# A change to a kernel

A Trainium2 kernel in Tile for eight cores. Each change is traced through the code before it is run; then its result is given, and at the end why.

## The inputs

From the reference program:

~~~python
kernel_name = 'mk_adj_preln_d2_adj_r2_cf1188'
~~~

The reference program's inputs, by name, type and shape, before any split over the cores:

~~~text
x: bfloat16 [2048, 512]
adj: bfloat16 [2048, 2048]
L1_gnn_W: bfloat16 [8, 512, 64]
L1_gnn_a1: bfloat16 [8, 64]
L1_gnn_a2: bfloat16 [8, 64]
L1_gnn_W1: bfloat16 [256, 512]
L1_gnn_b1: bfloat16 [256]
L1_gnn_W2: bfloat16 [128, 256]
L1_gnn_b2: bfloat16 [128]
L1_gnn_W3: bfloat16 [256, 128]
L1_gnn_b3: bfloat16 [256]
L1_gnn_W4: bfloat16 [512, 256]
L1_gnn_b4: bfloat16 [512]
~~~

## The kernel

This version passes the check below.

~~~python
import contextlib
from concourse.libnrt import PhysicalAddress, get_dma_mask_from_physical, logical_to_physical_core_id
from concourse import mybir
import concourse.bass as bass
BF = mybir.dt.bfloat16
F32 = mybir.dt.float32
ALU = mybir.AluOpType
AF = mybir.ActivationFunctionType
AX = mybir.AxisListType
GROUPS = [list(range(8))]
K1 = 8
K2 = 12
P1 = 7
BIG = 1e30
NWARM = 18
def input_shard_spec():
    return {}
def kernel(tc, ins, outs):
    nc = tc.nc
    V, A, P, T = nc.vector, nc.scalar, nc.gpsimd, nc.tensor
    x, adj = ins["x"], ins["adj"]
    out = outs[0]
    A.preload_act_table_set("natural_log_exp_and_others")
    def gather(dst, src, i):
        inc = cc.remote_dma_broadcast_einops(dst, src, remote_sem=cc.sems[i], repeat="R p f -> S p R f")
        cc.wait_inc(cc.sems[i], inc, acquire=[dst])
    with contextlib.ExitStack() as es:
        sb = es.enter_context(tc.sbuf_pool(name="sb", bufs=1))
        pt = es.enter_context(tc.psum_pool(name="pt", bufs=2))
        pm = es.enter_context(tc.psum_pool(name="pm", bufs=3))
        pa = es.enter_context(tc.psum_pool(name="pa", bufs=2))
        po = es.enter_context(tc.psum_pool(name="po", bufs=1))
        ident = sb.tile([128, 128], BF, name="ident")
        onesf = sb.tile([128, 128], BF, name="onesf")
        P.memset(onesf[:], 1.0)
        P.affine_select(ident[:], onesf[:], pattern=[[-1, 128]], compare_op=ALU.is_equal, fill=0.0,
                        base=0, channel_multiplier=1)
        stat = sb.tile([128, 8, 4], F32, name="stat")
        zf0 = sb.tile([128, 4096], BF, name="zf0")
        zf1 = sb.tile([128, 4096], BF, name="zf1")
        zf0c = [zf0[:, c * 2048:(c + 1) * 2048].rearrange("p (r f) -> p r f", r=8) for c in range(2)]
        dall = sb.tile([128, 8, 32], F32, name="dall")
        wst = [sb.tile([128, 8, 3, 2, 66], BF, name=f"wst{j}") for j in range(4)]
        cl = sb.tile([128, 8, 128], BF, name="cl")
        P.memset(cl[:], 0.0)
        P.memset(cl[32:33], 1.0)
        fin = [zf0[:].rearrange("p (r f) -> p r f", r=8), zf1[:].rearrange("p (r f) -> p r f", r=8)]
        cc = es.enter_context(tc.collective(replica_groups=GROUPS, sems=12,
                                            shared_outs=[stat[:], zf0[:], zf1[:], dall[:], cl[:], *(w[:] for w in wst)]))
        ET = mybir.EngineType
        es.enter_context(tc.manual_schedule(engines={ET.PE, ET.Activation, ET.DVE, ET.Pool}))
        zeros = sb.tile([128, 512], BF, name="zeros")
        V.memset(zeros[:], 0.0)
        epst = sb.tile([128, 1], F32, name="epst")
        V.memset(epst[:], 1e-5)
        rr = sb.tile([128, 8, 256], BF, name="rr")
        P.memset(rr[:], 0.0)
        P.tensor_scalar(rr[0:8], ident[0:8, 0:8].unsqueeze(2).to_broadcast([8, 8, 256]), -1.0, None, op0=ALU.mult)
        l0_cm = tc.sbuf_pool(name="l0", bufs=1)
        l0 = l0_cm.__enter__()
        row0 = nc.sync.partition_id() * 256
        arow = l0.tile([128, 2, 2048], BF, name="arow")
        acol = l0.tile([128, 16, 256], BF, name="acol")
        xo = sb.tile([128, 2, 512], BF, name="xo")
        xf = l0.tile([128, 16, 512], BF, name="xf")
        nc.sync.dma_start(out=xo[:], in_=x[bass.ds(row0, 256), :].rearrange("(t p) f -> p t f", p=128))
        for q in range(4):
            nc.sync.dma_start(out=arow[:, :, q * 512:(q + 1) * 512],
                              in_=adj[bass.ds(row0, 256), q * 512:(q + 1) * 512].rearrange("(t p) m -> p t m", p=128))
        for q in range(4):
            nc.sync.dma_start(out=acol[:, q * 4:(q + 1) * 4, :],
                              in_=adj[q * 512:(q + 1) * 512, bass.ds(row0, 256)].rearrange("(k p) n -> p k n", p=128))
        def load_x(lo, hi):
            nc.sync.dma_start(out=xf[:, lo:hi, :], in_=x[lo * 128:hi * 128, :].rearrange("(k p) f -> p k f", p=128))
        load_x(0, 4)
        load_x(4, 7)
        o1p = po.tile([128, 2, 256], F32, name="o1p", tag="o1p")
        def warm(n):
            for _ in range(n):
                T.matmul(o1p[:].rearrange("p a n -> p (a n)"), lhsT=zeros[:, 0:128], rhs=zeros[:], start=True, stop=False, skip_group_check=True)
        warm(8)
        st = sb.tile([128, 2, 6], F32, name="st")
        mv = sb.tile([128, 2, 2], F32, name="mv")
        for t in range(2):
            V.bn_stats(st[:, t, :], xo[:, t, :])
            V.bn_aggr(mv[:, t, :], st[:, t, :])
        vare = sb.tile([128, 2], F32, name="vare")
        nmean = sb.tile([128, 2], F32, name="nmean")
        V.tensor_scalar(vare[:], mv[:, :, 1], 1e-5, None, op0=ALU.add)
        sqv = sb.tile([128, 2], F32, name="sqv")
        V.tensor_scalar(nmean[:], mv[:, :, 0], -1.0, None, op0=ALU.mult)
        rsum = sb.tile([128, 2, 5], F32, name="rsum")
        V.memset(rsum[:, :, 4:5], 1.0)
        junk = l0.tile([128, 2, 512], BF, name="junk")
        at = sb.tile([128, 16, 256], BF, name="at")
        sp = l0.tile([128, 16, 256], BF, name="sp")
        rs = sb.tile([128, 2], F32, name="rs")
        tps = []
        degp = pm.tile([128, 2], F32, name="degp", tag="mm")
        T.matmul(degp[:], lhsT=zeros[:, 0:128], rhs=zeros[:, 0:2], start=True, stop=False, skip_group_check=True)
        def sum_cols(q):
            for k in range(q * 4, q * 4 + 4):
                for t in range(2):
                    T.matmul(degp[:, t:t + 1], lhsT=acol[:, k, t * 128:(t + 1) * 128], rhs=onesf[:, 0:1], start=False,
                             stop=k == 15, skip_group_check=True)
        def sum_rows(q):
            A.activation(junk[:, 0, :], arow[:, 0, q * 512:(q + 1) * 512], AF.Copy, scale=0.5, accum_out=rsum[:, 0, q:q + 1])
            V.tensor_scalar(junk[:, 1, :], arow[:, 1, q * 512:(q + 1) * 512], 0.5, 0.0, op0=ALU.mult, op1=ALU.add,
                            accum_out=rsum[:, 1, q:q + 1])
        def turn(q):
            tps.append(pt.tile([128, 4, 256], BF, name="tp", tag="tp"))
            for kk in range(4):
                for t in range(2):
                    k = q * 4 + kk
                    T.transpose(tps[q][:, kk, t * 128:(t + 1) * 128], arow[:, t, k * 128:(k + 1) * 128], ident[:])
        def keep(eng, q):
            (eng.copy if eng is A else eng.tensor_copy)(at[:, q * 4:(q + 1) * 4, :], tps[q][:])
        def add_s(q):
            V.tensor_tensor(sp[:, q * 4:(q + 1) * 4, :], at[:, q * 4:(q + 1) * 4, :], acol[:, q * 4:(q + 1) * 4, :], op=ALU.add)
        sum_rows(0)
        turn(0)
        keep(A, 0)
        sum_rows(1)
        turn(1)
        keep(V, 1)
        sum_rows(2)
        sum_rows(3)
        turn(2)
        sum_cols(0)
        sum_cols(1)
        turn(3)
        sum_cols(2)
        sum_cols(3)
        keep(A, 2)
        V.tensor_reduce(rs[:], rsum[:], axis=AX.X, op=ALU.add)
        A.activation(sqv[:], vare[:], AF.Ln)
        A.activation(sqv[:], sqv[:], AF.Exp, scale=0.5)
        keep(V, 3)
        add_s(0)
        warm(NWARM)
        deg = sb.tile([128, 2], F32, name="deg")
        qq_ = sb.tile([128, 2], F32, name="qq_")
        pay = sb.tile([128, 2, 2], F32, name="pay")
        dinv = sb.tile([128, 2], F32, name="dinv")
        dhal = sb.tile([128, 2], F32, name="dhal")
        V.scalar_tensor_tensor(deg[:], degp[:], 0.5, rs[:], op0=ALU.mult, op1=ALU.add)
        V.scalar_tensor_tensor(qq_[:], deg[:], 1e-30, vare[:], op0=ALU.max, op1=ALU.mult)
        add_s(1)
        A.activation(qq_[:], qq_[:], AF.Ln)
        A.activation(qq_[:], qq_[:], AF.Exp, scale=-0.5)
        V.scalar_tensor_tensor(pay[:, :, 0], deg[:], 0.0, qq_[:], op0=ALU.is_gt, op1=ALU.mult)
        V.tensor_mul(pay[:, :, 1], nmean[:], pay[:, :, 0])
        gather(stat[:], pay[:].rearrange("p t c -> p (t c)"), 0)
        for k in (7, 10, 13):
            V.tensor_copy(xf[:, k, 0:1], pay[:, 0, 0:1])
        add_s(2)
        load_x(7, 10)
        load_x(10, 13)
        load_x(13, 16)
        wsb = sb.tile([128, 4, 8, 64], BF, name="wsb")
        ab = sb.tile([128, 2, 512], BF, name="ab")
        w1 = sb.tile([128, 2, 512], BF, name="w1")
        w2 = sb.tile([128, 256], BF, name="w2")
        w3 = sb.tile([128, 2, 128], BF, name="w3")
        w4 = sb.tile([128, 4, 256], BF, name="w4")
        bb = sb.tile([128, 8], BF, name="bb")
        b4 = sb.tile([128, 512], BF, name="b4")
        for tl in (wsb[:, 0, 0, 0:1], wsb[:, 1, 0, 0:1], wsb[:, 2, 0, 0:1], wsb[:, 3, 0, 0:1], ab[:, 0, 0:1], ab[:, 1, 0:1],
                   w2[:, 0:1], w3[:, 0, 0:1]):
            P.tensor_copy(tl, pay[:, 0, 0:1])
        for kt in range(4):
            nc.sync.dma_start(out=wsb[:, kt], in_=ins["L1_gnn_W"][:, kt * 128:(kt + 1) * 128, :].rearrange("h p d -> p h d"))
        nc.sync.dma_start(out=ab[:, 0, :], in_=ins["L1_gnn_a1"][:, :].flatten().partition_broadcast(128))
        nc.sync.dma_start(out=ab[:, 1, :], in_=ins["L1_gnn_a2"][:, :].flatten().partition_broadcast(128))
        nc.sync.dma_start(out=w2[:], in_=ins["L1_gnn_W2"][:, :])
        nc.sync.dma_start(out=w3[:], in_=ins["L1_gnn_W3"][:, :].rearrange("(t p) f -> p t f", p=128))
        g = l0.tile([128, 16, 512], BF, name="g")
        for k in range(16):
            sc, bi = stat[:, k // 2, (k % 2) * 2:(k % 2) * 2 + 1], stat[:, k // 2, (k % 2) * 2 + 1:(k % 2) * 2 + 2]
            if k in (1, 3, 6, 8, 10, 12, 14):
                A.activation(g[:, k, :], xf[:, k, :], AF.Relu, bias=bi, scale=sc)
                continue
            eng = P if k == 15 else V
            eng.tensor_scalar(g[:, k, :], xf[:, k, :], sc, bi, op0=ALU.mult, op1=ALU.add)
            if k in (0, 2, 15):
                eng.tensor_scalar(g[:, k, :], g[:, k, :], 0.0, None, op0=ALU.max)
            elif k in (5, 9, 13):
                two = g[:, 4:6, :] if k == 5 else g[:, k - 2:k + 1:2, :]
                V.tensor_scalar(two, two, 0.0, None, op0=ALU.max)
            if k == 2:
                add_s(3)
        go = l0.tile([128, 2, 512], BF, name="go")
        V.tensor_mul(dinv[:], sqv[:], pay[:, :, 0])
        V.tensor_scalar(dhal[:], dinv[:], 0.5, None, op0=ALU.mult)
        for t in range(2):
            V.tensor_scalar(go[:, t, :], xo[:, t, :], pay[:, t, 0:1], pay[:, t, 1:2], op0=ALU.mult, op1=ALU.add)
            V.tensor_scalar(go[:, t, :], go[:, t, :], 0.0, dinv[:, t:t + 1], op0=ALU.max, op1=ALU.mult)
        wa = sb.tile([128, 4, 2, 8], BF, name="wa")
        wt = l0.tile([128, 4, 2, 8, 64], BF, name="wt")
        waf = sb.tile([128, 4, 2, 8], F32, name="waf")
        wrep = sb.tile([128, 4, 8, 128], BF, name="wrep")
        def make_wa(i, cs):
            for c in cs:
                (P if i else V).tensor_tensor(wt[:, c, i], wsb[:, c], ab[:, i, :].rearrange("p (h d) -> p h d", h=8), op=ALU.mult)
                V.tensor_reduce(waf[:, c, i, :], wt[:, c, i], axis=AX.X, op=ALU.add)
        zo = [l0.tile([128, 512], BF, name=f"zo{t}") for t in range(2)]
        zps = [pm.tile([128, 512], F32, name="zp", tag="mm") for t in range(2)]
        for t, k in [(t, k) for k in range(8) for t in range(2)] + [(t, k) for t in range(2) for k in range(8, 16)]:
            T.matmul(zps[t][:], lhsT=sp[:, k, t * 128:(t + 1) * 128], rhs=g[:, k, :], start=k == 0, stop=k == 15)
        for t in range(2):
            V.scalar_tensor_tensor(zo[t][:], zps[t][:], dhal[:, t:t + 1], go[:, t, :], op0=ALU.mult, op1=ALU.add)
            if t == 0:
                for c in range(2):
                    gather(zf0c[c], zo[0][:, c * 256:c * 256 + 256], 1 if c == 0 else 10)
            else:
                gather(fin[1], zo[1][:], 2)
                for tl in (w1[:, 0, 0:1], w4[:, 0, 0:1], bb[:, 0:1], bb[:, 2:3], bb[:, 3:4], b4[:, 0:1]):
                    P.tensor_copy(tl, zo[1][:, 0:1])
                nc.sync.dma_start(out=w1[:], in_=ins["L1_gnn_W1"][:, :].rearrange("(t p) f -> p t f", p=128))
                nc.sync.dma_start(out=b4[:], in_=ins["L1_gnn_b4"][:].partition_broadcast(128))
                nc.sync.dma_start(out=w4[:], in_=ins["L1_gnn_W4"][:, :].rearrange("(t p) f -> p t f", p=128))
                nc.sync.dma_start(out=bb[:, 0:2], in_=ins["L1_gnn_b1"][:].rearrange("(t p) -> p t", p=128))
                nc.sync.dma_start(out=bb[:, 2:3], in_=ins["L1_gnn_b2"][:].rearrange("(t p) -> p t", p=128))
                nc.sync.dma_start(out=bb[:, 3:5], in_=ins["L1_gnn_b3"][:].rearrange("(t p) -> p t", p=128))
            make_wa(0, (2 * t, 2 * t + 1))
        mask = sb.tile([128, 16, 256], BF, name="mask")
        mbias = sb.tile([128, 16 - K2, 256], BF, name="mbias")
        atg = at[:].rearrange("p (r t) n -> p t r n", t=2)
        V.tensor_copy(wa[:, :, 0], waf[:, :, 0])
        make_wa(1, range(4))
        P.tensor_copy(wrep[:], wa[:, :, 0, :].unsqueeze(3).to_broadcast([128, 4, 8, 128]))
        V.tensor_copy(wa[:, :, 1], waf[:, :, 1])
        P.tensor_scalar(mbias[:], atg[:, 1, K2 - 8:8], 0.0, -BIG, op0=ALU.is_le, op1=ALU.mult)
        P.tensor_scalar(mask[:].rearrange("p (t r) n -> p t r n", t=2), atg, 0.0, None, op0=ALU.is_gt)
        bf32 = sb.tile([128, 5], F32, name="bf32")
        w1t = sb.tile([128, 4, 256], BF, name="w1t")
        w2t = sb.tile([128, 2, 128], BF, name="w2t")
        w3t = sb.tile([128, 256], BF, name="w3t")
        w4t = sb.tile([128, 2, 512], BF, name="w4t")
        tp = pt.tile([128, 4, 128], BF, name="tp2", tag="tp")
        for c in range(2):
            T.transpose(tp[:, c, :], w2[:, c * 128:(c + 1) * 128], ident[:])
            T.transpose(tp[:, 2 + c, :], w3[:, c, :], ident[:])
        A.copy(w2t[:], tp[:, 0:2, :])
        A.copy(w3t[:], tp[:, 2:4, :].rearrange("p a b -> p (a b)"))
        st2 = sb.tile([128, 2, 6], F32, name="st2")
        mv2 = sb.tile([128, 2, 2], F32, name="mv2")
        rs2 = sb.tile([128, 2], F32, name="rs2")
        nb2 = sb.tile([128, 2], F32, name="nb2")
        h2 = sb.tile([128, 2, 512], BF, name="h2")
        h2t = sb.tile([128, 4, 256], BF, name="h2t")
        yps = [pm.tile([128, 512], F32, name="yp", tag="mm") for t in range(2)]
        for t in range(2):
            T.matmul(yps[t][:], lhsT=ident[:], rhs=xo[:, t, :], start=True, stop=False, skip_group_check=True)
        for c in range(2):
            for t in range(2):
                for r in range(8):
                    T.matmul(yps[t][:, c * 256:c * 256 + 256], lhsT=at[:, r * 2, t * 128:(t + 1) * 128], rhs=zf0c[c][:, r, :],
                             start=False, stop=False, skip_group_check=True)
        for t in range(2):
            for r in range(8):
                T.matmul(yps[t][:], lhsT=at[:, r * 2 + 1, t * 128:(t + 1) * 128], rhs=fin[1][:, r, :],
                         start=False, stop=r == 7, skip_group_check=True)
        l0_cm.__exit__(None, None, None)
        at_cm = tc.sbuf_pool(name="att", bufs=1)
        ap_ = at_cm.__enter__()
        wk_cm = tc.sbuf_pool(name="wk", bufs=2)
        wk = wk_cm.__enter__()
        dpt = pm.tile([128, 160], F32, name="dp", tag="mm")
        dp = dpt[:, 0:32].rearrange("p (t h) -> p t h", t=2)
        dtp = dpt[0:8, 32:160]
        rps, wps = {}, {}
        def make_d(t):
            for c in range(4):
                T.matmul(dp[:, t, :], lhsT=h2t[:, c, t * 128:(t + 1) * 128], rhs=wa[:, c].rearrange("p a h -> p (a h)"), start=c == 0, stop=c == 3)
        def make_r(j, ts=(0, 1)):
            if 0 in ts:
                rps[j] = pa.tile([128, 2, 256], F32, name="rp", tag="acc")
            n = slice(ts[0] * 128, ts[-1] * 128 + 128)
            for b in range(2):
                for c in range(4):
                    T.matmul(rps[j][:, b, n], lhsT=wrep[:, c, 2 * j + b, :], rhs=h2t[:, c, n], start=c == 0, stop=c == 3)
        def make_w(g, t):
            if t == 0:
                wps[g] = (pm if g else pt).tile([128, 2, 2, 2, 64], F32, name="wp", tag="mm" if g else "tp")
            for j in range(2):
                for c in range(4):
                    T.matmul(wps[g][:, j, t].rearrange("p a d -> p (a d)"), lhsT=h2t[:, c, t * 128:(t + 1) * 128],
                             rhs=wsb[:, c, g * 4 + j * 2:g * 4 + j * 2 + 2].rearrange("p h d -> p (h d)"), start=c == 0, stop=c == 3)
        def ln_stats(t):
            V.bn_stats(st2[:, t, :], yps[t][:])
            V.bn_aggr(mv2[:, t, :], st2[:, t, :])
            A.activation(rs2[:, t:t + 1], mv2[:, t, 1:2], AF.Ln, bias=epst[:, 0:1])
            A.activation(rs2[:, t:t + 1], rs2[:, t:t + 1], AF.Exp, scale=-0.5)
        def ln_rows(t):
            V.scalar_tensor_tensor(nb2[:, t:t + 1], mv2[:, t, 0:1], -1.0, rs2[:, t:t + 1], op0=ALU.mult, op1=ALU.mult)
            A.activation(h2[:, t, :], yps[t][:], AF.Relu, bias=nb2[:, t:t + 1], scale=rs2[:, t:t + 1])
        def ln_turn(t):
            hp = pt.tile([128, 4, 128], BF, name="tph", tag="tp")
            for c in range(4):
                T.transpose(hp[:, c, :], h2[:, t, c * 128:(c + 1) * 128], ident[:])
            V.tensor_copy(h2t[:, :, t * 128:(t + 1) * 128], hp[:])
        w1p = pa.tile([128, 4, 256], BF, name="w1p", tag="acc")
        w4p = pa.tile([128, 2, 512], BF, name="w4p", tag="acc")
        for c in range(4):
            for t in range(2):
                T.transpose(w1p[:, c, t * 128:(t + 1) * 128], w1[:, t, c * 128:(c + 1) * 128], ident[:])
        ln_stats(0)
        ln_rows(0)
        A.copy(w1t[:], w1p[:])
        V.bn_stats(st2[:, 1, :], yps[1][:])
        V.bn_aggr(mv2[:, 1, :], st2[:, 1, :])
        ln_turn(0)
        A.activation(rs2[:, 1:2], mv2[:, 1, 1:2], AF.Ln, bias=epst[:, 0:1])
        A.activation(rs2[:, 1:2], rs2[:, 1:2], AF.Exp, scale=-0.5)
        ln_rows(1)
        for c in range(2):
            for t in range(4):
                T.transpose(w4p[:, c, t * 128:(t + 1) * 128], w4[:, t, c * 128:(c + 1) * 128], ident[:])
        A.copy(w4t[:], w4p[:])
        make_d(0)
        make_w(0, 0)
        make_r(0, (0,))
        warm(4)
        ln_turn(1)
        make_d(1)
        for c in range(4):
            T.matmul(dtp, lhsT=wa[:, c, 1, :], rhs=h2t[:, c, 128:256], start=c == 0, stop=c == 3)
        clo = sb.tile([8, 128], BF, name="clo")
        dso = sb.tile([128, 2, 16], F32, name="dso")
        vo = sb.tile([128, 2, 8], F32, name="vo")
        co = sb.tile([128, 8], F32, name="co")
        rb = ap_.tile([128, 8, 256], BF, name="rb")
        c2 = ap_.tile([128, 16, 8, 2], BF, name="c2")
        negc = ap_.tile([128, 16, 8], F32, name="negc")
        who = ap_.tile([128, 4, 3, 2, 66], BF, name="who")
        def exp_r(j):
            A.activation(rb[:, 2 * j:2 * j + 2, :], rps[j][:], AF.Exp, scale=-0.8)
            V.tensor_copy(rr[32:33, 2 * j:2 * j + 2, :], rb[32:33, 2 * j:2 * j + 2, :])
        def send_w(j):
            vj = vo[:, :, j * 2:j * 2 + 2].unsqueeze(3)
            V.tensor_tensor(who[:, j, 0:2, :, 0:64], wps[j // 2][:, j % 2], vj.to_broadcast([128, 2, 2, 64]), op=ALU.mult)
            V.tensor_tensor(who[:, j, 2], who[:, j, 1], co[:, j * 2:j * 2 + 2].unsqueeze(2).to_broadcast([128, 2, 66]), op=ALU.mult)
            gather(wst[j][:].rearrange("p r t h d -> p r (t h d)"), who[:, j].rearrange("p t h d -> p (t h d)"), 4 + j)
        V.tensor_copy(dso[:], dp)
        gather(dall[:], dso[:].rearrange("p t h -> p (t h)"), 3)
        V.tensor_scalar(vo[:], dso[:, :, 8:16], 60.0, -60.0, op0=ALU.min, op1=ALU.max)
        A.activation(vo[:], vo[:], AF.Exp, scale=0.2)
        A.activation(clo[:], dtp, AF.Exp, scale=0.8)
        gather(cl[0:8], clo[:], 11)
        A.activation(co[:], dso[:, 1, 8:16], AF.Exp, scale=0.8)
        for j in range(4):
            V.tensor_copy(who[:, j, 0:2, :, 64:66], vo[:, :, j * 2:j * 2 + 2].unsqueeze(3).to_broadcast([128, 2, 2, 2]))
        make_r(0, (1,))
        make_w(0, 1)
        send_w(0)
        exp_r(0)
        for t in range(2):
            A.activation(c2[:, t * 8:t * 8 + 8], dall[:, :, t * 16 + 8:t * 16 + 16].unsqueeze(3).to_broadcast([128, 8, 8, 2]), AF.Exp, scale=0.8)
        V.tensor_scalar(negc[:], c2[:, :, :, 0], -1.0, None, op0=ALU.mult)
        make_r(1)
        make_w(1, 0)
        make_w(1, 1)
        for t in range(2):
            T.matmul(yps[t][:], lhsT=ident[:], rhs=b4[:], start=False, stop=True, skip_group_check=True)
        enct = ap_.tile([128, 4, 256], BF, name="enct")
        accs, ens = {}, {}
        def head(h):
            j, b = h // 2, h % 2
            four = "p k (n two) -> p k n two"
            xd = wk.tile([128, K1, 256], BF, name="xd")
            xa = wk.tile([128, K2 - K1, 256], BF, name="xa")
            qd = wk.tile([128, P1, 256], BF, name="qd", bufs=4)
            qp = wk.tile([128, K2 - P1, 256], BF, name="qp", bufs=4)
            qa = wk.tile([128, 16 - K2, 256], BF, name="qa", bufs=4)
            V.tensor_tensor(xd[:].rearrange(four, two=2),
                            rb[:, h, :].unsqueeze(1).to_broadcast([128, K1, 256]).rearrange(four, two=2),
                            c2[:, 0:K1, h, :].unsqueeze(2).to_broadcast([128, K1, 128, 2]), op=ALU.max)
            if h < 2:
                send_w(h + 1)
            V.tensor_tensor(qd[:], xd[:, 0:P1], mask[:, 0:P1], op=ALU.mult)
            for k in range(K1, K2):
                A.activation(xa[:, k - K1, :], rb[:, h, :], AF.Relu, bias=negc[:, k, h:h + 1])
            P.tensor_tensor(qp[:, 0:K1 - P1], xd[:, P1:K1], mask[:, P1:K1], op=ALU.mult)
            P.tensor_tensor(qp[:, K1 - P1:K2 - P1], xa[:], mask[:, K1:K2], op=ALU.mult)
            for k in range(K2, 16, 2):
                gp = pt.tile([128, 2, 256], F32, name="gp", tag="tp")
                T.matmul(gp[:].rearrange("p a n -> p (a n)"), lhsT=ident[:], rhs=mbias[:, k - K2:k - K2 + 2].rearrange("p a n -> p (a n)"),
                         start=True, stop=False, skip_group_check=True)
                for i in range(2):
                    T.matmul(gp[:, i, :], lhsT=cl[:, k + i - 8, :], rhs=rr[:, h, :], start=False, stop=True, skip_group_check=True)
                A.activation(qa[:, k - K2:k - K2 + 2, :], gp[:], AF.Relu)
            def mm():
                if b == 0:
                    accs[j] = pa.tile([128, 2, 2, 65], F32, name="acc", tag="acc")
                    T.matmul(accs[j][:].rearrange("p a t d -> p (a t d)"), lhsT=zeros[:, 0:128], rhs=zeros[:, 0:260], start=True, stop=False, skip_group_check=True)
                acc = accs[j]
                for t in range(2):
                    ns = slice(t * 128, (t + 1) * 128)
                    for k in range(K1, 16):
                        T.matmul(acc[:, b, t, :], lhsT=mask[:, k, ns], rhs=wst[j][:, k % 8, 2, b, 0:65],
                                 start=False, stop=False, skip_group_check=True)
                for k in [*range(P1), *range(K2, 16), *range(P1, K2)]:
                    q, i = (qd, k) if k < P1 else (qp, k - P1) if k < K2 else (qa, k - K2)
                    for t in range(2):
                        ns = slice(t * 128, (t + 1) * 128)
                        T.matmul(acc[:, b, t, :], lhsT=q[:, i, ns], rhs=wst[j][:, k % 8, k // 8, b, 0:65],
                                 start=False, stop=k == K2 - 1, skip_group_check=True)
            return mm
        zzs, ees, ens, tps = {}, {}, {}, {}
        def norm_a(j):
            acc = accs[j]
            rd = wk.tile([128, 2, 2], F32, name="rd")
            zz = zzs[j] = wk.tile([128, 2, 2, 64], F32, name="zz")
            ee = ees[j] = wk.tile([128, 2, 2, 64], F32, name="ee")
            V.reciprocal(rd[:], acc[:, :, :, 64])
            V.tensor_tensor(zz[:].rearrange("p t a d -> p a t d"), acc[:, :, :, 0:64], rd[:].unsqueeze(3).to_broadcast([128, 2, 2, 64]), op=ALU.mult)
            V.tensor_scalar(ee[:], zz[:], 0.0, None, op0=ALU.min)
        def norm_b(j):
            A.activation(ees[j][:], ees[j][:], AF.Exp)
        def norm_c(j):
            en = ens[j] = wk.tile([128, 2, 2, 64], BF, name="en")
            V.scalar_tensor_tensor(en[:], ees[j][:], -1.0, zzs[j][:], op0=ALU.add, op1=ALU.max)
        def norm_d(j):
            tp = tps[j] = pm.tile([128, 256], BF, name="tpe", tag="mm")
            for t in range(2):
                T.transpose(tp[:, t * 128:(t + 1) * 128], ens[j][:, t].rearrange("p a d -> p (a d)"), ident[:])
        def norm_e(j):
            A.copy(enct[:, j, :], tps[j][:])
        def norm_f(j):
            for o in range(2):
                T.matmul(o1p[:, o, :], lhsT=w1t[:, j, o * 128:(o + 1) * 128], rhs=enct[:, j, :], start=False, stop=j == 3, skip_group_check=True)
        mms = {}
        for h in range(8):
            if h >= 5 and h % 2:
                norm_b((h - 5) // 2)
            if h >= 6 and h % 2 == 0:
                norm_e((h - 6) // 2)
            mms[h] = head(h)
            if h == 0:
                exp_r(1)
                make_r(2)
                V.tensor_copy(bf32[:], bb[:, 0:5])
            elif h == 1:
                exp_r(2)
                make_r(3)
                send_w(3)
            elif h == 2:
                exp_r(3)
            if h >= 4 and h % 2 == 0:
                norm_a((h - 4) // 2)
            if h >= 2:
                mms[h - 2]()
            if h >= 5 and h % 2:
                norm_c((h - 5) // 2)
                norm_d((h - 5) // 2)
            if h >= 6 and h % 2 == 0:
                norm_f((h - 6) // 2)
        norm_e(1)
        mms[6]()
        norm_a(2)
        norm_b(2)
        norm_c(2)
        norm_f(1)
        norm_d(2)
        mms[7]()
        norm_e(2)
        norm_f(2)
        norm_a(3)
        norm_b(3)
        norm_c(3)
        norm_d(3)
        norm_e(3)
        norm_f(3)
        o1 = ap_.tile([128, 2, 256], BF, name="o1")
        o2 = ap_.tile([128, 256], BF, name="o2")
        o3 = ap_.tile([128, 2, 256], BF, name="o3")
        A.activation(o1[:, 0, :], o1p[:, 0, :], AF.Relu, bias=bf32[:, 0:1])
        V.tensor_scalar(o1[:, 1, :], o1p[:, 1, :], bf32[:, 1:2], 0.0, op0=ALU.add, op1=ALU.max)
        mp = pm.tile([128, 256], F32, name="mp", tag="mm")
        for c in range(2):
            T.matmul(mp[:], lhsT=w2t[:, c, :], rhs=o1[:, c, :], start=c == 0, stop=c == 1)
        A.activation(o2[:, 0:128], mp[:, 0:128], AF.Relu, bias=bf32[:, 2:3])
        V.tensor_scalar(o2[:, 128:256], mp[:, 128:256], bf32[:, 2:3], 0.0, op0=ALU.add, op1=ALU.max)
        for o in range(2):
            mp = pt.tile([128, 256], F32, name="mp", tag="tp")
            T.matmul(mp[:], lhsT=w3t[:, o * 128:(o + 1) * 128], rhs=o2[:], start=True, stop=True)
            if o == 0:
                A.activation(o3[:, o, :], mp[:], AF.Relu, bias=bf32[:, 3 + o:4 + o])
            else:
                V.tensor_scalar(o3[:, o, :], mp[:], bf32[:, 3 + o:4 + o], 0.0, op0=ALU.add, op1=ALU.max)
        for t in range(2):
            for c in range(2):
                T.matmul(yps[t][:], lhsT=o3[:, c, t * 128:(t + 1) * 128], rhs=w4t[:, c, :], start=False, stop=c == 1, skip_group_check=True)
        A.copy(fin[0][:, 0, :], yps[0][:])
        V.tensor_copy(fin[1][:, 0, :], yps[1][:])
        orow = out[:, :].rearrange("(r t p) f -> p r t f", p=128, t=2)
        for t in range(2):
            nc.sync.dma_start(out=orow[:, 0, t, :], in_=fin[t][:, 0, :])
        for arm in tc.SwitchCoreId([ET.Pool], n=128):
            node, here, rank = arm.node_id_4, int(arm) % 128, arm.logical % 8
            def physical(r):
                return logical_to_physical_core_id(arm.logical - rank + r, node, trn_type="TRN2")
            root = PhysicalAddress.from_phys(physical(0), node_id=node)
            for t in range(2):
                if rank:
                    cc.remote_dma(fin[t][:, rank, :], fin[t][:, 0, :], remote_sem=cc.sems[8 + t], pid=root.pnc, routing_id=root.rid,
                                  dma_engine_mask=get_dma_mask_from_physical(here, physical(0)))
                else:
                    inc = sum(get_dma_mask_from_physical(physical(r), here).bit_count() for r in range(1, 8))
                    cc.wait_inc(cc.sems[8 + t], inc, acquire=[fin[t][:, 1:8, :]])
        for t in range(2):
            nc.sync.dma_start(out=orow[:, 1:8, t, :], in_=fin[t][:, 1:8, :])
        wk_cm.__exit__(None, None, None)
        at_cm.__exit__(None, None, None)
~~~

## The check

Each version is built for the chip and then run in the instruction-level simulator with its race detector on. The run must end, and the outputs must be finite and agree with the reference within bounds. A version can fail by a data race, a semaphore race, a deadlock, NaN or inf, wrong values, a read of memory that it has not written, or a refusal by the build. The simulator fills memory that was never written with NaN and refuses most reads of bytes that still belong to an earlier tile. Tile gives a tile its slot at its first write; tiles of one tag take their slots in the order in which the code first writes them, while other ready work may be reordered; a deadlock over slots is found when the kernel is built.

## Change 1, to the kernel above

~~~diff
--- before.py
+++ after.py
@@ -12,6 +12,7 @@
 K2 = 12
 P1 = 7
 BIG = 1e30
+LIMIT = 60.0
 NWARM = 18
 def input_shard_spec():
     return {}
@@ -408,6 +409,79 @@
                                  start=False, stop=k == K2 - 1, skip_group_check=True)
             return mm
         zzs, ees, ens, tps = {}, {}, {}, {}
+        far = sb.tile([128, 4], F32, name="far")
+        bad = sb.tile([128, 1], BF, name="bad")
+        flag = sb.tile([1, 1], mybir.dt.int32, name="flag")
+        def check_range():
+            V.tensor_reduce(far[:, 0:1], dall[:].rearrange("p r c -> p (r c)"), axis=AX.X, op=ALU.max, apply_absolute_value=True)
+        def check_rows():
+            V.tensor_reduce(far[:, 1:2], accs[0][:, 0, :, 64], axis=AX.X, op=ALU.min)
+            V.tensor_scalar(far[:, 2:3], far[:, 1:2], 0.0, None, op0=ALU.is_le)
+            V.scalar_tensor_tensor(bad[:], far[:, 0:1], LIMIT, far[:, 2:3], op0=ALU.is_gt, op1=ALU.add)
+        def sum_bad():
+            fp = pm.tile([1, 1], F32, name="fp", tag="mm")
+            T.matmul(fp[:], lhsT=onesf[:, 0:1], rhs=bad[:], start=True, stop=True)
+            V.tensor_copy(flag[:], fp[:])
+        def slow_attention():
+            with tc.sbuf_pool(name="sl", bufs=1) as sl:
+                identf = sl.tile([128, 128], F32, name="identf")
+                onesl = sl.tile([128, 128], F32, name="onesl")
+                diag = sl.tile([128, 4, 128], F32, name="diag")
+                ar = sl.tile([128, 2048], BF, name="ar")
+                yes = sl.tile([128, 2048], F32, name="yes")
+                no = sl.tile([128, 2048], F32, name="no")
+                e = sl.tile([128, 2048], F32, name="e")
+                pr = sl.tile([128, 2048], BF, name="pr")
+                prt = sl.tile([128, 4, 128], BF, name="prt")
+                iv = sl.tile([128, 8, 2, 8], F32, name="iv")
+                top = sl.tile([128, 4], F32, name="top")
+                zs = sl.tile([128, 64], F32, name="zs")
+                es_ = sl.tile([128, 64], F32, name="es_")
+                ens_ = sl.tile([128, 2, 64], BF, name="ens_")
+                V.tensor_copy(identf[:], ident[:])
+                V.memset(onesl[:], 1.0)
+                dv = dall[:].rearrange("p r (t c) -> p r t c", t=2)[:, :, :, 8:16]
+                V.tensor_scalar(iv[:], dv, 60.0, -60.0, op0=ALU.min, op1=ALU.max)
+                A.activation(iv[:], iv[:], AF.Exp, scale=-0.2)
+                for t in range(2):
+                    nc.sync.dma_start(out=ar[:], in_=adj[bass.ds(row0 + t * 128, 128), :])
+                    V.tensor_scalar(yes[:], ar[:], 0.0, None, op0=ALU.is_gt)
+                    V.tensor_scalar(no[:], yes[:], 1.0, 9e15, op0=ALU.subtract, op1=ALU.mult)
+                    for h in range(8):
+                        j, b = h // 2, h % 2
+                        for q in range(4):
+                            ep = pt.tile([128, 512], F32, name="ep", tag="tp")
+                            for kk in range(4):
+                                k = q * 4 + kk
+                                V.tensor_scalar(diag[:, kk], identf[:], dv[:, k // 2, k % 2, h:h + 1], None, op0=ALU.mult)
+                                T.matmul(ep[:, kk * 128:kk * 128 + 128], lhsT=onesl[:], rhs=diag[:, kk], start=True, stop=True)
+                            V.tensor_scalar(e[:, q * 512:q * 512 + 512], ep[:], dso[:, t, h:h + 1], None, op0=ALU.add)
+                        V.scalar_tensor_tensor(e[:], e[:], 0.2, e[:], op0=ALU.mult, op1=ALU.max)
+                        V.tensor_tensor(e[:], e[:], yes[:], op=ALU.mult)
+                        V.tensor_tensor(e[:], e[:], no[:], op=ALU.add)
+                        V.tensor_reduce(top[:, 0:1], e[:], axis=AX.X, op=ALU.max)
+                        V.tensor_scalar(e[:], e[:], top[:, 0:1], None, op0=ALU.subtract)
+                        A.activation(pr[:], e[:], AF.Exp, accum_out=top[:, 1:2])
+                        zp = pa.tile([128, 64], F32, name="zps", tag="acc")
+                        for q in range(4):
+                            pp = pt.tile([128, 4, 128], BF, name="pp", tag="tp")
+                            for kk in range(4):
+                                k = q * 4 + kk
+                                T.transpose(pp[:, kk], pr[:, k * 128:k * 128 + 128], ident[:])
+                                V.tensor_scalar(prt[:, kk], pp[:, kk], iv[:, k // 2, k % 2, h:h + 1], None, op0=ALU.mult)
+                                T.matmul(zp[:], lhsT=prt[:, kk], rhs=wst[j][:, k // 2, k % 2, b, 0:64], start=k == 0, stop=k == 15)
+                        V.reciprocal(top[:, 2:3], top[:, 1:2])
+                        V.tensor_scalar(zs[:], zp[:], top[:, 2:3], None, op0=ALU.mult)
+                        V.tensor_scalar(es_[:], zs[:], 0.0, None, op0=ALU.min)
+                        A.activation(es_[:], es_[:], AF.Exp)
+                        V.scalar_tensor_tensor(ens_[:, b], es_[:], -1.0, zs[:], op0=ALU.add, op1=ALU.max)
+                        if b:
+                            pe_ = pa.tile([128, 128], BF, name="pe_", tag="acc")
+                            T.transpose(pe_[:], ens_[:].rearrange("p a d -> p (a d)"), ident[:])
+                            A.copy(enct[:, j, t * 128:t * 128 + 128], pe_[:])
+                for o in range(2):
+                    for j in range(4):
+                        T.matmul(o1p[:, o, :], lhsT=w1t[:, j, o * 128:(o + 1) * 128], rhs=enct[:, j, :], start=j == 0, stop=j == 3, skip_group_check=True)
         def norm_a(j):
             acc = accs[j]
             rd = wk.tile([128, 2, 2], F32, name="rd")
@@ -447,6 +521,12 @@
                 send_w(3)
             elif h == 2:
                 exp_r(3)
+                check_range()
+            elif h == 5:
+                check_rows()
+                sum_bad()
+            elif h == 7:
+                unsafe = nc.values_load(flag[:], engines=[ET.PE, ET.Activation, ET.DVE, ET.SP], min_val=0, max_val=256)
             if h >= 4 and h % 2 == 0:
                 norm_a((h - 4) // 2)
             if h >= 2:
@@ -472,6 +552,9 @@
         norm_d(3)
         norm_e(3)
         norm_f(3)
+        wk_cm.__exit__(None, None, None)
+        with tc.If(unsafe > 0):
+            slow_attention()
         o1 = ap_.tile([128, 2, 256], BF, name="o1")
         o2 = ap_.tile([128, 256], BF, name="o2")
         o3 = ap_.tile([128, 2, 256], BF, name="o3")
@@ -511,5 +594,4 @@
                     cc.wait_inc(cc.sems[8 + t], inc, acquire=[fin[t][:, 1:8, :]])
         for t in range(2):
             nc.sync.dma_start(out=orow[:, 1:8, t, :], in_=fin[t][:, 1:8, :])
-        wk_cm.__exit__(None, None, None)
         at_cm.__exit__(None, None, None)
~~~

### Trace

**Step 1. The hunks in order.**
- `LIMIT = 60.0`: a new constant.
- New tiles in `sb`: `far` [128,4] F32, `bad` [128,1] BF, `flag` [1,1] int32. New functions: `check_range`, `check_rows`, `sum_bad` (PSUM tile `fp`, pool `pm`, tag "mm") and `slow_attention` (pool `sl`, PSUM tags "tp" and "acc", writes to `enct` and `o1p`).
- Head loop: `check_range()` at h=2, `check_rows()` and `sum_bad()` at h=5, `values_load` on PE, Activation, DVE and SP at h=7.
- After `norm_f(3)`: `wk_cm.__exit__` moves up, then `with tc.If(unsafe > 0)`.
- The end: the old `wk_cm.__exit__` goes.

**Step 2. `check_range`: who wrote `dall` and `far[:, 0:1]`?** `gather(dall[:], ...)` ends in `cc.wait_inc(cc.sems[3], inc, acquire=[dst])`, and the `c2` activations already read `dall` after it. All 8 ranks × 32 columns are filled, and "p (r c)" gives 256 columns reduced to one. Input and output are SBUF F32, so no narrow accumulation arises. `dall` gets no second gather, so no peer overwrites it during this read.

**Step 3. `check_rows`: is column 64 of head 0 finished, and is the bank still `accs[0]`?** The "acc" tag has two slots. `accs[0]` is first written in `mms[0]` (h=2), and `mms[1]` at h=3 ends writes to that bank. `accs[1]` starts in `mms[2]` (h=4). `accs[2]` starts in `mms[4]` at h=6, taking the slot of `accs[0]`. The new read at h=5 is issued before it, and the slot's release waits for every accessor. The view `accs[0][:, 0, :, 64]` is [128,2] and lies inside 65 columns. Column 64 holds sums weighted by `who[..., 64:66]`, so those bytes are written. `far` columns 0, 1 and 2 are each written by V before they are read. `bad` takes 0, 1 or 2, exact in BF.

**Step 4. `fp`: does the "mm" tag still have a slot?** Three slots exist. Two belong to `yps[0]` and `yps[1]` until the final copies. The third goes from `dpt` to `wps[1]`, and then, in first-write order, to `fp` at h=5 and `tpe` of `norm_d(0)` later in the same trip. `wps[1]` is last read by `send_w(3)` at h=1. So `fp` gets the slot, `V.tensor_copy(flag[:], fp[:])` releases it, and `tpe` follows.

Can the engines wait in a circle at h=5? V issues the `flag` copy, which needs PE's `fp` matmul. That matmul stands behind head(5)'s `gp` matmuls, which need ACT to drain earlier `gp` tiles. ACT's `norm_b(0)` needs `ee` from V's `norm_a(0)`, issued at h=4. ACT's `xa` for head 5 takes the slot of head 3, read by Pool, whose `xd` comes from V earlier. `xd` for head 5 is issued before `flag`. Pool's `qp` has four slots, and head 1's was consumed in `mms[1]` at h=3. No edge returns to a V instruction behind the `flag` copy, so the loop is open.

**Step 5. Operand rules of the flag.** The matmul has K=128, M=1, N=1, both operands BF, with `start=True`. The Trainium skill's PSUM page says a first matmul clears bits over the whole bank in its quadrant; no live group shares this bank, since `yps` and `o1p` are in others. V writes int32 to SBUF from PSUM, which is legal. The maximum is 128 × 2 = 256, equal to `max_val=256`.

**Step 6. `values_load` at h=7: is `flag` written first?** Its only writer is the V copy at h=5, a tracked tile, so each of the four engines' loads waits for it, DVE's included. PE's own contribution was issued two trips before, so PE is not waiting on work behind itself. SP has only later DMAs to delay.

**Step 7. Is the branch taken?** `far[:, 2:3]` is 1 only if a head 0 row sum is at or below 0. The passing code divides by that sum in `norm_a`, and a zero there would give infinity; it is reported to pass, and the weights are not negative. The other term needs |d| above 60. The printed lines clip the second term at ±60 and pass, which suggests smaller values; the input generator is left out. The branch must therefore be sound either way.

**Step 8. The branch body: engines and indices.** Instructions inside use V, A, T and `nc.sync`: exactly DVE, Activation, PE and SP of the load. Pool has none. `bass.ds(row0 + t * 128, 128)` ends at row0+256, the bound of the earlier loads, and SP owns `row0`.

`ep` is 512 F32, one bank, with four single-matmul groups on disjoint columns; later starts clear bits and leave data. "tp" and "acc" have two slots each; their former holders (`gp`, `accs[2]`, `accs[3]`) were read by `norm_a(2)`, `norm_a(3)` and the Relus beforehand. `zp` accumulates k=0 to 15 in its own bank while `pp` uses another.

First trip: k=0 reads rank 0, tile 0. Middle: k=7 reads `wst[j][:, 3, 1, b, 0:64]`. Last: k=15 reads rank 7, tile 1. Node k·128+p is rank k//2, tile k%2, matching the row load "(t p)". `wst` values carry exp(0.2·clip(d)) and `iv` multiplies by its inverse. `dv` takes columns 8:16 of each t, the same half as `c2`.

For `o1p`, o=0 runs four matmuls with start at j=0; then o=1 clears the bank's bits, but o=0 is complete, so its data stays. `enct` is rewritten for every j and t before that.

**Step 9. Space and pool order.** `wk` is popped after its last user, `norm_d(3)`, which reads `ens[3]`; nothing later names a `wk` tile. `sl` needs about 38 KB: 3 × 8192, 2 × 4096, 2048, 1024 and small tiles. `wk` held about 50 KB, so no peak grows. `sl` closes before `o1`, `o2`, `o3` are first written in `ap_`, and `at_cm` closes last, so nesting holds. V's first writes into `sl` may overlap `qp` or `xd`, touched by Pool and PE; the tile releases depend on all accessors.

**Step 10. After the branch.** `o1p` is read by A and V after either path; in the untaken path `norm_f(3)` filled it with `stop=j == 3`. The warm matmuls wrote zeros there, so the passing sum is unchanged. The `yps` banks are untouched inside. Exp is in the preloaded set. No collective sits inside, so cores deciding differently cannot leave a peer waiting. How Tile balances semaphores for a skipped body that Pool does not enter is not printed; no line shows it failing.

**Step 11. Weighing.** No certain fault was found. The riskiest access is the h=5 read of `accs[0]` together with `fp` in the one free "mm" slot; `T.matmul` of `accs[2]` coming only at h=6, and `send_w(3)` ending `wps[1]` at h=1, close it. The remaining doubt is a builder objection around the branch or the register load, and behind it a hang. The forecast is a pass.

Verdict before the run: it passes the check (chance of passing: 74 in 100).

### Result

The version passed the check.

## Why change 1 passed

A near version deadlocked:

~~~text
concourse.bass_interp.DeadlockException: Deadlock detected!
Tile pe__1607 (needed by I-1374, BassTileConditionalBlock from kernel.py::556) is waiting for a slot of tag 'mm' of pool 'pm' (bufs=3); only 2 of that tag's slots are held (by yp_464, yp_465), but this control-flow block can't start until as many are free as its body uses.
If the tiles on a line above must be live at the same time, raise bufs= for their tag or give some of them another tag.
Core 0, ins I-3102, InstActivation from kernel.py::561 deadlocked waiting for instruction I-3093, InstMatmult from kernel.py::484 to complete in instruction I-3102
[cut]
~~~

From that version to this one:

~~~diff
--- before.py
+++ after.py
@@ -477,5 +477,5 @@
                         V.scalar_tensor_tensor(ens_[:, b], es_[:], -1.0, zs[:], op0=ALU.add, op1=ALU.max)
                         if b:
-                            pe_ = pm.tile([128, 128], BF, name="pe_", tag="mm")
+                            pe_ = pa.tile([128, 128], BF, name="pe_", tag="acc")
                             T.transpose(pe_[:], ens_[:].rearrange("p a d -> p (a d)"), ident[:])
                             A.copy(enct[:, j, t * 128:t * 128 + 128], pe_[:])
~~~

The place most easily broken is the start of `with tc.If(unsafe > 0)`. The rule comes from the message: a control-flow block "can't start until as many are free as its body uses". Free slots are therefore demanded before the block, not only at each tile's turn inside it.

The near version wrote `pe_ = pm.tile(..., tag="mm")`. Tag "mm" has three slots. `yps[0]` and `yps[1]` hold two until `A.copy(fin[0][:, 0, :], yps[0][:])` and the matching V copy, which come after the block. One slot stays free, while the body, unrolled over `t` and the odd heads, makes eight `pe_` tiles. The message prints no required number, but it must exceed one. The Activation it names as waiting on a matmul is likely the first `o1` Relu behind the block's `o1p` matmul, a consequence.

This version writes `pe_ = pa.tile([128, 128], BF, name="pe_", tag="acc")`. Both "acc" slots are free at the block: `accs[2]` and `accs[3]` are last read by `norm_a(2)` and `norm_a(3)`. The body's other PSUM tiles, `zp`, `ep` and `pp`, use "acc" and "tp", whose last `gp` tiles were drained by head 7's Relus. The body takes nothing from "mm".

On a chip. No chip run of this version is shown, and a pass in the simulator leaves that open.

The trace in hindsight. Step 8 decided it: "their former holders" of "tp" and "acc" were read beforehand, and both facts recount correctly. It did not state the rule that a block needs its slots free at its start, and step 11 put the chief risk at `accs[0]` and `fp` instead, so the real risk was closed only in part.

Step 9 is false in "so no peak grows": `far`, `bad` and `flag` add 16 + 2 + 4 = 22 bytes to `sb`, before padding, while `wk` is open.

Step 7's "which suggests smaller values" was a guess, since the input generator is left out. The result settles the doubt about the build, and the doubt about a hang at the branch and the register load on the path that the simulator took. Whether the slow path ran, and its values if taken, stay open.

To carry over. When a change puts new PSUM tiles inside a Tile `If`, check for each tag of those tiles which tiles that the body does not use stay live across the block, because, as the message puts it, the block "can't start until as many are free as its body uses".
